# A change to a kernel

A Trainium2 kernel in raw Bass. Each change is traced through the code before it is run; then its result is given, and at the end why.

## The inputs

From the reference program:

~~~python
kernel_name = 'mk_adaln_d2_jaxref_r8_f8a209'
~~~

The reference program's inputs, by name, type and shape:

~~~text
L0_attn_x: float32 [16, 512, 128]
L0_attn_W_q: float32 [128, 128]
L0_attn_W_k: float32 [128, 128]
L0_attn_W_v: float32 [128, 128]
L0_attn_W_o: float32 [128, 128]
L0_attn_W_down_kv: float32 [128, 32]
L0_attn_W_up_k: float32 [32, 128]
L0_attn_W_up_v: float32 [32, 128]
L0_ffn_router_w: float32 [8, 128]
L0_ffn_router_b: float32 [8]
L0_ffn_lang_w: float32 [4, 128]
L0_ffn_lang_b: float32 [4]
L0_ffn_w1: float32 [8, 128, 512]
L0_ffn_b1: float32 [8, 512]
L0_ffn_w2: float32 [8, 512, 128]
L0_ffn_b2: float32 [8, 128]
L0_c: float32 [16, 128]
L0_wmod: float32 [128, 768]
L1_attn_w_qkv: float32 [128, 384]
L1_attn_w_out: float32 [128, 128]
L1_ffn_router_w: float32 [128, 8]
L1_ffn_router_b: float32 [8]
L1_ffn_w1: float32 [8, 128, 1024]
L1_ffn_b1: float32 [8, 1024]
L1_ffn_w2: float32 [8, 512, 128]
L1_ffn_b2: float32 [8, 128]
L1_c: float32 [16, 128]
L1_wmod: float32 [128, 768]
~~~

## The kernel

This version passes the check below. Parts that the changes do not touch are left out, as marked.

~~~python
from contextlib import ExitStack
import numpy as np
import concourse.bass as bass
from concourse import mybir
F32 = mybir.dt.float32
BF16 = mybir.dt.bfloat16
ALU = mybir.AluOpType
ACT = mybir.ActivationFunctionType
AX = mybir.AxisListType
P = 128
NB, S, D = 16, 512, 128
NH, HD = 16, 8
# ... lines 13 to 26 left out
def constants():
# ... lines 28 to 32 left out
    rows = np.stack([q_behind, q_before, k_behind, k_before]).astype(np.float32)
# ... lines 34 to 36 left out
    ident = np.eye(P, dtype=np.float32)
# ... lines 38 to 42 left out
    head = (np.arange(P)[:, None] // HD % 4 == np.arange(4)[None, :]).astype(np.float32)
# ... lines 44 to 51 left out
    def sem(name):
        taken.append(nc.alloc_semaphore(name=prefix + name))
        return taken[-1]
# ... lines 55 to 59 left out
def modulation(nc, cT, wmod, cols, gates, shifts):
    with ExitStack() as ctx:
        sb = lambda n, s, d=F32: ctx.enter_context(nc.sbuf_tensor(n, s, d))
        sem = semaphores_of(nc, ctx, "mo_")
# ... lines 64 to 74 left out
        loaded, expd, dve, mm_cols, mm_gates, stored = (sem("mod_" + n) for n in
# ... lines 76 to 134 left out
def decayed_attention(nc, x, xo, cols, gates, w_q, w_k, w_v, w_o, w_down, w_up_k, w_up_v, k_rows, k_late, k_ident):
    with ExitStack() as ctx:
        sb = lambda n, s, d=F32: ctx.enter_context(nc.sbuf_tensor(n, s, d))
        ps = lambda n, s: ctx.enter_context(nc.psum_tensor(n, s, F32))
        sem = semaphores_of(nc, ctx, "da_")
        ident = sb("ident", [P, P])
        identb = sb("identb", [P, P], BF16)
        late = sb("late", [P, 2 * S - P])
        rows = sb("rows", [P, 4, S])
# ... lines 144 to 183 left out
        pmisc = ps("pmisc", [P, S])
        const_in = sem("const_in")
        turned = sem("turned")
        cleared = sem("cleared")
# ... lines 188 to 205 left out
        misc_full = sem("misc_full")
        misc_free = sem("misc_free")
# ... lines 208 to 217 left out
        recip = sem("recip")
        otok_ready = sem("otok_ready")
        oT_ready = sem("oT_ready")
        gated = sem("gated")
        xout_ready = sem("xout_ready")
# ... lines 223 to 258 left out
        with nc.Block() as block:
# ... lines 260 to 265 left out
                def hold(s, v):
                    sp.wait_ge(s, v)
                    sp.sem_inc(tick["sp"], 1)
# ... lines 269 to 318 left out
                def hold(s, v):
                    pe.wait_ge(s, v)
                    pe.sem_inc(tick["pe"], 1)
# ... lines 322 to 496 left out
            def _(act):
                def hold(s, v):
                    act.wait_ge(s, v)
                    act.sem_inc(tick["act"], 1)
                def normalise(p, par):
# ... lines 502 to 504 left out
                    for c in range(NC):
                        last = nc.scalar.activation(xn[:, c, :], xin[par][:, c, :], ACT.Identity,
                                                    bias=nmr[:, c:c + 1], scale=rstd[:, c:c + 1])
                    last.then_inc(xn_ready, 1)
                def modulate(p, par, n):
                    hold(misc_full, n + 1)
                    nc.scalar.activation(hT[:], pmisc[:], ACT.Identity, bias=mcol[par][:, 0:1],
                                         scale=mcol[par][:, 1:2]).then_inc(misc_free, 1)
# ... lines 513 to 553 left out
                nc.scalar.activation(wq_turned[:].rearrange("p (d h) -> p d h", d=HD),
                                     wq[:].rearrange("p (h d) -> p d h", d=HD), ACT.Copy).then_inc(turned, 1)
                nc.scalar.activation(wup_turned[:].rearrange("p (d h) -> p d h", d=HD),
                                     wup[:, 0, :].rearrange("p (h d) -> p d h", d=HD), ACT.Copy).then_inc(turned, 1)
                def after(s_from, value, s_to):
                    hold(s_from, value)
                    act.sem_inc(s_to, 1)
# ... lines 561 to 571 left out
                def values(b, par, n):
                    hold(misc_full, n + 1)
                    nc.scalar.activation(vx[par][:, :, :, 0:HD], pmisc[:].rearrange("p (c h d) -> p c h d", c=NC, h=NH),
                                         ACT.Copy).then_inc(misc_free, 1)
# ... lines 576 to 632 left out
            def _(dve):
                def hold(s, v):
                    dve.wait_ge(s, v)
                    dve.sem_inc(tick["dve"], 1)
                for par in range(2):
                    nc.vector.memset(vx[par][:, :, :, HD:HD + 1], 1.0).then_inc(cleared, 1)
                    nc.vector.memset(vx[par][:, :, :, HD + 1:], 0.0)
                    nc.vector.memset(stack_kb[par][0:KMAX, :, :], 0.0)
                    nc.vector.memset(stack_kb[par][KMAX:P, :, :], 1.0).then_inc(cleared, 1)
                    nc.vector.memset(stack_ka[par][0:KMAX, :, :], 0.0)
                    nc.vector.memset(stack_ka[par][KMAX:P, :, :], 1.0).then_inc(cleared, 1)
                nc.vector.memset(half[:], -0.5)
                nc.vector.memset(pot[:], 0.0).then_inc(cleared, 1)
                dve.wait_ge(const_in, 160)
                def statistics(p, par, nth):
# ... lines 648 to 658 left out
                    nc.vector.tensor_scalar(mv[:, :, 1], mv[:, :, 1], LN_EPS, None, ALU.add).then_inc(stats, 1)
                def shift(p):
                    hold(rstd_ready, p + 1)
                    nc.vector.scalar_tensor_tensor(out=nmr[:], in0=mv[:, :, 0], scalar=-1.0, in1=rstd[:],
                                                   op0=ALU.mult, op1=ALU.mult).then_inc(nmr_ready, 1)
                def decay(p, which, n):
# ... lines 665 to 670 left out
                    nc.vector.tensor_tensor(full[:, 1, :], pmisc[:], rows[:, 2 * which + 1, :], ALU.mult)\
                        .then_inc(misc_free, 1)
# ... lines 673 to 684 left out
                def split_maxima(unit, u):
# ... lines 686 to 688 left out
                    nc.vector.tensor_scalar(cpart[:, par, :, 0, :], c, -1.0, None, ALU.mult).then_inc(csplit, 1)
                    hold(csplit, 4 * unit + 1)
                    nc.vector.scalar_tensor_tensor(out=crest[:], in0=c, scalar=-1.0, in1=cpart[:, par, :, 0, :],
                                                   op0=ALU.mult, op1=ALU.subtract).then_inc(csplit, 1)
# ... lines 693 to 697 left out
                def normalise_heads(unit, u, n):
# ... lines 699 to 702 left out
                    nc.vector.reciprocal(rsum[:], t[:, :, :, HD]).then_inc(recip, 1)
                    hold(recip, unit + 1)
                    nc.vector.tensor_tensor(otok[:, :, 32 * u:32 * u + 32].rearrange("p c (j d) -> p c j d", j=4),
                                            t[:, :, :, 0:HD],
                                            rsum[:].unsqueeze(3).to_broadcast([P, NC, 4, HD]),
                                            ALU.mult).then_inc(misc_free, 1)
                    hold(misc_free, n + 1)
                    dve.sem_inc(otok_ready, 1)
# ... lines 711 to 713 left out
                def add_residual(b, par, nth, n):
                    hold(misc_full, n + 1)
                    hold(res_in[par], 32 * (nth + 1))
                    nc.vector.tensor_tensor(xout, pmisc[:].rearrange("p (c d) -> p c d", c=NC),
                                            gate[par][:].unsqueeze(1).to_broadcast([P, NC, D]), ALU.mult)\
                        .then_inc(misc_free, 1)
                    hold(misc_free, n + 1)
                    nc.vector.tensor_tensor(xout, xout, xres[par][:], ALU.add).then_inc(xout_ready, 1)
# ... lines 722 to 771 left out
            def _(pool):
                def hold(s, v):
                    pool.wait_ge(s, v)
                    pool.sem_inc(tick["pool"], 1)
# ... lines 776 to 797 left out
                pool.wait_ge(cleared, 7)
# ... lines 799 to 823 left out
                                remainder(b + 2, 1)
                            if f == 15:
                                low(b + 2, 1)
# ... lines 827 to 832 stand in the diff
    def __init__(self, eng, sem, tick):
        self.eng, self.sem, self.tick, self.base, self.count = eng, sem, tick, 0, 0
    def start(self, base):
# ... lines 836 to 841 left out
def pairs(eng, body, n):
    body(0)
    with eng.Fori(1, n) as i:
        body(eng.snap(i))
def later(i):
    return not isinstance(i, int) or i > 0
def route(nc, name, x, shifts, w_router, biases, k_ident, k_prefix, k_iota, k_base, k_row, xs, pos_out, weight_out, cnt_out,
          top):
    nl = w_router.shape[1]
    with ExitStack() as ctx:
        sb = lambda n, s, d=F32: ctx.enter_context(nc.sbuf_tensor(f"{name}_{n}", s, d))
        ps = lambda n, s: ctx.enter_context(nc.psum_tensor(f"{name}_{n}", s, F32))
        sem = semaphores_of(nc, ctx, name + "_")
        U32 = mybir.dt.uint32
        ident = sb("ident", [P, P])
        before = sb("before", [P, P])
        ones = sb("ones", [P, P])
        wr = sb("wr", [P, nl])
        bias = sb("bias", [P, nl])
# ... lines 861 to 881 left out
        both = sb("both", [P, NC, NE])
# ... lines 883 to 893 left out
        const_in, cleared, x_in, x_used, h_ready, hT_full, hT_ready, log_full, exp_in, exp_out, hot_ready, pre_full, \
            pos_ready, stats, rstd_ready, chain_s, tail_ready, cnt_saved = (
                sem(n) for n in ("const_in", "cleared", "x_in", "x_used", "h_ready", "hT_full", "hT_ready",
# ... lines 897 to 904 left out
        with nc.Block() as block:
            @block.sync
            def _(sp):
                def hold(s, v):
                    sp.wait_ge(s, v)
                    sp.sem_inc(tick["sp"], 1)
# ... lines 911 to 916 left out
                for bvec in biases:
                    n = bvec.shape[0]
                    sp.dma_start(bias[:, o:o + n], bvec.unsqueeze(0).to_broadcast([P, n])).then_inc(const_in, 16)
                    o += n
                sp.wait_ge(cleared, 1)
# ... lines 922 to 924 left out
                with sp.Fori(0, NB) as b:
# ... lines 926 to 928 left out
                    sp.dma_start(shift[:], shifts[b].unsqueeze(0).to_broadcast([P, 2, D])).then_inc(x_in, 16)
# ... lines 930 to 932 left out
                sp.wait_ge(zeroed, 16 * (NE * TILE // P))
            @block.tensor
            def _(pe):
                def hold(s, v):
                    pe.wait_ge(s, v)
                    pe.sem_inc(tick["pe"], 1)
                pe.wait_ge(const_in, 16 * (6 + len(biases)))
                pe.wait_ge(cleared, 1)
# ... lines 941 to 964 left out
            def _(act):
                def hold(s, v):
                    act.wait_ge(s, v)
                    act.sem_inc(tick["act"], 1)
                with act.Fori(0, NB) as b:
                    b = act.snap(b)
                    hold(hT_full, b + 1)
                    nc.scalar.activation(hT[:], ph[:], ACT.Copy).then_inc(hT_ready, 1)
# ... lines 973 to 978 left out
            def _(dve):
                def hold(s, v):
                    dve.wait_ge(s, v)
                    dve.sem_inc(tick["dve"], 1)
# ... lines 983 to 986 left out
                nc.vector.memset(half[:], -0.5).then_inc(cleared, 1)
# ... lines 988 to 1000 left out
                def batch(b, i, par):
# ... lines 1002 to 1009 left out
                    nc.vector.tensor_scalar(mv[:, :, 1], mv[:, :, 1], LN_EPS, None, ALU.add).then_inc(stats, 1)
# ... lines 1011 to 1072 left out
                def pair(i):
                    for par in range(2):
                        batch(2 * i + par, i, par)
                        assert chain.count == CHAIN, (chain.count, CHAIN)
# ... lines 1077 to 1084 left out
            def _(pool):
                def hold(s, v):
                    pool.wait_ge(s, v)
                    pool.sem_inc(tick["pool"], 1)
                pool.wait_ge(cleared, 1)
# ... lines 1090 to 1113 left out
                pool.wait_ge(zeroed2, 16 * NE * (TILE // P))
# ... lines 1115 to 1121 left out
def experts(nc, name, xs, ys, cnt, w1, b1T, w2, b2, k_ident, k_tiles, glu, top):
    NT = top * NB * S // TILE + NE
    NJ = HID // P
    with ExitStack() as ctx:
        sb = lambda n, s, d=F32: ctx.enter_context(nc.sbuf_tensor(f"{name}_{n}", s, d))
        ps = lambda n, s: ctx.enter_context(nc.psum_tensor(f"{name}_{n}", s, F32))
        sem = semaphores_of(nc, ctx, name + "_")
        I32 = mybir.dt.int32
        ident = sb("ident", [P, P])
        ids = sb("ids", [1, NT])
        cn = sb("cn", [1, NE])
        cni = sb("cni", [1, NE], I32)
        cnt_t = sb("cnt_t", [1, NE])
        cum = sb("cum", [1, NE])
        hit = sb("hit", [1, 2, NE, NT])
        who = sb("who", [1, NT])
# ... lines 1138 to 1159 stand in the diff
        with nc.Block() as block:
            @block.sync
            def _(sp):
                def hold(s, v):
                    sp.wait_ge(s, v)
                    sp.sem_inc(tick["sp"], 1)
                sp.dma_start(ident[:], k_ident).then_inc(const_in, 16)
# ... lines 1167 to 1177 stand in the diff
                        sp.dma_start(xt[par][:], xs[bass.ds(row, TILE), :].rearrange("(c p) d -> p c d", p=P))\
                            .then_inc(loaded[par], 16)
                        sp.dma_start(w1s[par][:], w1[ex]).then_inc(loaded[par], 16)
                        sp.dma_start(b1s[par][:], b1T[ex]).then_inc(loaded[par], 16)
                        sp.dma_start(w2s[par][:], w2[ex].rearrange("(j p) d -> p j d", p=P)).then_inc(loaded[par], 16)
                        sp.dma_start(b2s[par][:], b2[ex].unsqueeze(0).to_broadcast([P, D])).then_inc(loaded[par], 16)
            @block.tensor
            def _(pe):
                def hold(s, v):
                    pe.wait_ge(s, v)
# ... lines 1188 to 1246 stand in the diff
                    dve.wait_ge(s, v)
                    dve.sem_inc(tick["dve"], 1)
                chain = Chain(dve, chain_s, tick["dve"])
                chain.start(0)
                dve.wait_ge(const_in, 48)
                tiles_before(nc, chain, cn, cni, cnt_t, cum)
                for e in range(NE):
                    nc.vector.tensor_scalar(hit[:, 0, e, :], ids[:], cum[:, e:e + 1], None, ALU.is_ge)
                    last = nc.vector.tensor_scalar(hit[:, 1, e, :], ids[:], cum[:, e:e + 1], cnt_t[:, e:e + 1], ALU.is_ge,
                                                   ALU.mult)
                chain(last)
                nc.vector.tensor_reduce(who[:], hit[:, 0].rearrange("p e t -> p t e"), AX.X, ALU.add)
                chain(nc.vector.tensor_reduce(first[:], hit[:, 1].rearrange("p e t -> p t e"), AX.X, ALU.add))
                chain(nc.vector.tensor_tensor(rowf[:], ids[:], first[:], ALU.subtract))
                chain(nc.vector.tensor_scalar(rowf[:], rowf[:], float(TILE), None, ALU.mult))
                chain(nc.vector.scalar_tensor_tensor(out=rowf[:], in0=who[:], scalar=float(REGION), in1=rowf[:],
# ... lines 1263 to 1291 stand in the diff
                    pool.wait_ge(s, v)
                    pool.sem_inc(tick["pool"], 1)
                pool.wait_ge(planned, 1)
                with pool.Fori(0, NT // 2) as i:
# ... lines 1296 to 1302 stand in the diff
                    pool.wait_ge(stored[par], 16 * (NT // 2))
def combine(nc, name, x, xo, ys, pos_in, weight_in, cnt, gates, k_iota, k_base, top):
    with ExitStack() as ctx:
        sb = lambda n, s, d=F32: ctx.enter_context(nc.sbuf_tensor(f"{name}_{n}", s, d))
        sem = semaphores_of(nc, ctx, name + "_")
# ... lines 1308 to 1319 left out
        add = sb("add", [P, NC, top])
# ... lines 1321 to 1325 left out
        loaded, pos_in_s, gathered, stored = ([sem(f"{n}{i}") for i in range(2)]
# ... lines 1327 to 1329 left out
        LOADS = 16 * (2 + (top == 2))
        with nc.Block() as block:
            @block.sync
            def _(sp):
                def hold(s, v):
                    sp.wait_ge(s, v)
                    sp.sem_inc(tick["sp"], 1)
                sp.dma_start(iota[:], k_iota.unsqueeze(0).to_broadcast([P, NC, NE])).then_inc(const_in, 16)
                sp.dma_start(base[:], k_base.unsqueeze(0).to_broadcast([P, NE])).then_inc(const_in, 16)
                sp.dma_start(cn[:], cnt[0].unsqueeze(0).to_broadcast([P, NE])).then_inc(const_in, 16)
                sp.sem_inc(done, 2)
                with sp.Fori(0, NB // 2) as i:
                    i = sp.snap(i)
                    for par in range(2):
# ... lines 1344 to 1346 left out
                        sp.dma_start(xin[par][:], x[b].rearrange("(c p) d -> p c d", p=P)).then_inc(loaded[par], 16)
                        sp.dma_start(gate[par][:], gates[b].unsqueeze(0).to_broadcast([P, D])).then_inc(loaded[par], 16)
                        if top == 2:
                            sp.dma_start(wts[par][:], weight_in[b]).then_inc(loaded[par], 16)
            @block.gpsimd
            def _(pool):
                def hold(s, v):
                    pool.wait_ge(s, v)
                    pool.sem_inc(tick["pool"], 1)
# ... lines 1356 to 1366 left out
            def _(dve):
                def hold(s, v):
                    dve.wait_ge(s, v)
                    dve.sem_inc(tick["dve"], 1)
                chain = Chain(dve, chain_s, tick["dve"])
                for par in range(2):
                    dve.sem_inc(stored[par], 16)
# ... lines 1374 to 1381 left out
                with dve.Fori(0, NB // 2) as i:
                    i = dve.snap(i)
                    for par in range(2):
# ... lines 1385 to 1417 left out
                        nc.vector.tensor_tensor(out[par][:], out[par][:], xin[par][:], ALU.add).then_inc(done, 1)
            @block.scalar
            def _(act):
                def hold(s, v):
                    act.wait_ge(s, v)
                    act.sem_inc(tick["act"], 1)
                with act.Fori(0, NB // 2) as i:
                    i = act.snap(i)
                    for par in range(2):
                        hold(done, 2 * i + par + 3)
                        act.dma_start(xo[2 * i + par].rearrange("(c p) d -> p c d", p=P), out[par][:])\
                            .then_inc(stored[par], 16)
                for par in range(2):
                    act.wait_ge(stored[par], 16 * (NB // 2 + 1))
WIN = 32
# ... lines 1433 to 1436 left out
def window_attention(nc, x, xo, cols, gates, w_qkv, w_out, k_ident, k_head, k_band):
    with ExitStack() as ctx:
        sb = lambda n, s, d=F32: ctx.enter_context(nc.sbuf_tensor("wa_" + n, s, d))
        ps = lambda n, s: ctx.enter_context(nc.psum_tensor("wa_" + n, s, F32))
        sem = semaphores_of(nc, ctx, "wa_")
        ident = sb("ident", [P, P])
        head = sb("head", [P, 4])
        band = sb("band", [P, 2, BPU, 2 * WIN])
# ... lines 1445 to 1451 left out
        stat = sb("stat", [P, NC, 6])
        mv = sb("mv", [P, NC, 2])
        rstd = sb("rstd", [P, NC])
# ... lines 1455 to 1460 stand in the diff
        s = [sb(f"s{i}", [P, BPU, 2 * WIN]) for i in range(4)]
        mx = [sb(f"mx{i}", [P, BPU]) for i in range(4)]
        sm = sb("sm", [P, 2, 4, BPU])
        pT = [sb(f"pT{i}", [P, 4, P]) for i in range(2)]
# ... lines 1465 to 1467 left out
        psc = [ps(f"psc{i}", [P, BPU, 2 * WIN]) for i in range(4)]
        ptr = ps("ptr", [P, 4, P])
        pov = ps("pov", [P, 4, 4, 2, 4 * HD])
# ... lines 1471 to 1480 stand in the diff
        tick = {e: sem("tick_" + e) for e in ("pe", "dve", "act", "pool", "sp")}
        ORDER = ["T2p", "WOp", "h", "q", "k", "v0", "v1"]
        PRO = ["h", "q", "k", "v0", "v1"]
        class Body:
            def __init__(self, b, half, par, at, prev=True, nxt=True):
                self.b, self.half, self.par, self.at, self.prev, self.nxt = b, half, par, at, prev, nxt
                self.uses = [n for n in ORDER if (prev or n not in ("T2p", "WOp")) and (nxt or n in ("T2p", "WOp"))]
# ... lines 1488 to 1501 left out
        with nc.Block() as block:
            @block.sync
            def _(sp):
                def hold(s_, v):
                    sp.wait_ge(s_, v)
                    sp.sem_inc(tick["sp"], 1)
# ... lines 1508 to 1510 left out
                def load(p, par):
                    if not isinstance(p, int) or p >= 2:
                        hold(ht_ready, p - 1)
                    sp.dma_start(xin[par][:], x[p].rearrange("(c p) d -> p c d", p=P)).then_inc(loaded[par], 16)
                    sp.dma_start(mcol[par][:], cols[p]).then_inc(loaded[par], 16)
                def load_residual(p, par):
# ... lines 1517 to 1519 left out
                    sp.dma_start(gate[par][:], gates[p].unsqueeze(0).to_broadcast([P, D])).then_inc(kept[par], 16)
                def store(b, par):
                    hold(xout_ready, b + 1)
                    sp.dma_start(xo[b].rearrange("(c p) d -> p c d", p=P), xout[par][:]).then_inc(stored[par], 16)
# ... lines 1524 to 1536 left out
                for par in range(2):
                    sp.wait_ge(stored[par], 16 * (NB // 2))
            @block.tensor
            def _(pe):
                def hold(s_, v):
                    pe.wait_ge(s_, v)
                    pe.sem_inc(tick["pe"], 1)
# ... lines 1544 to 1546 left out
                def four(src, n):
# ... lines 1548 to 1550 left out
                    last.then_inc(misc_full, 1)
# ... lines 1552 to 1554 left out
                def project(p, which, n):
# ... lines 1556 to 1558 left out
                    nc.tensor.matmul(pmisc[:], wqkv[:, which * D:(which + 1) * D], hT[:, WIN:], start=True, stop=True)\
                        .then_inc(misc_full, 1)
                def values(q, n):
                    misc(n)
                    for m in range(4):
                        for w in range(2):
                            o = WIN * (2 * (4 * q + m) + w)
                            last = nc.tensor.matmul(pmisc[64 * w:64 * w + 64, m * D:(m + 1) * D], hT[:, o:o + 2 * WIN],
                                                    wqkv[:, 2 * D:3 * D], start=True, stop=True, skip_group_check=True)
                    last.then_inc(misc_full, 1)
                def scores(b, par, u):
                    n = UNITS * b + u
# ... lines 1571 to 1576 stand in the diff
                        blk = BPU * h2 + i
                        last = nc.tensor.matmul(psc[g][:, i, :], qm[par][:, blk, 4 * g:4 * g + 4].rearrange("p j q -> p (j q)"),
                                                kT[par][:, WIN * blk:WIN * blk + 2 * WIN], start=True, stop=True,
                                                skip_group_check=True)
                    last.then_inc(scored, 1)
                def turn_p(b, u):
                    n = UNITS * b + u
                    hold(exped, n + 1)
                    if not isinstance(n, int) or n >= 1:
                        hold(pT_ready, n)
                    for m in range(4):
                        last = nc.tensor.transpose(ptr[:, m, :], s[u % 4][:, 2 * m:2 * m + 2, :]
                                                   .rearrange("p b k -> p (b k)"), ident[:])
                    last.then_inc(turned, 1)
                def weigh(b, par, u):
# ... lines 1592 to 1600 left out
                    last.then_inc(weighed, 1)
                def project_out(b, n):
# ... lines 1603 to 1607 left out
                    last.then_inc(misc_full, 1)
                pe.wait_ge(const_in, 80)
                pe.wait_ge(cleared, 2)
# ... lines 1611 to 1651 left out
            def _(act):
                def hold(s_, v):
                    act.wait_ge(s_, v)
                    act.sem_inc(tick["act"], 1)
                def after(s_from, value, s_to):
                    hold(s_from, value)
                    act.sem_inc(s_to, 1)
                def normalise(p, par):
                    hold(nmr_ready, p + 1)
                    if not isinstance(p, int) or p >= 1:
                        hold(ht_ready, p)
                    for c in range(NC):
                        last = nc.scalar.activation(xn[:, c, :], xin[par][:, c, :], ACT.Identity,
                                                    bias=nmr[:, c:c + 1], scale=rstd[:, c:c + 1])
                    last.then_inc(xn_ready, 1)
                def modulate(p, par, n):
                    hold(misc_full, n + 1)
                    nc.scalar.activation(hT[:, WIN:], pmisc[:], ACT.Identity, bias=mcol[par][:, 0:1],
                                         scale=mcol[par][:, 1:2]).then_inc(misc_free, 1)
                    after(misc_free, n + 1, ht_ready)
# ... lines 1672 to 1688 stand in the diff
                        hold(misc_full, at + q + 1)
                        for w in range(2):
                            rows = slice(64 * w, 64 * w + 64)
                            last = nc.scalar.activation(vw[par][rows, 4 * q:4 * q + 4, w, :],
                                                        pmisc[rows].rearrange("p (m d) -> p m d", m=4), ACT.Copy)
                        last.then_inc(misc_free, 1)
                    after(misc_free, at + 2, kv_ready)
# ... lines 1696 to 1698 left out
                def keep_turned(b, u):
# ... lines 1700 to 1703 left out
                    nc.scalar.activation(pT[u % 2][:], ptr[:], ACT.Copy).then_inc(pT_ready, 1)
                act.wait_ge(const_in, 80)
                act.wait_ge(cleared, 2)
# ... lines 1707 to 1731 left out
                keep(oT[:], pmisc[:], at)
                after(misc_free, at + 1, oT_ready)
            @block.vector
            def _(dve):
                def hold(s_, v):
                    dve.wait_ge(s_, v)
                    dve.sem_inc(tick["dve"], 1)
                nc.vector.memset(half[:], -0.5)
                nc.vector.memset(hT[:, 0:WIN], 0.0)
                for par in range(2):
                    nc.vector.memset(kT[par][:, 0:WIN], 0.0)
# ... lines 1743 to 1748 stand in the diff
                        hold(xn_ready, p)
                    for c in range(NC):
                        last = nc.vector.bn_stats(stat[:, c, :], xin[par][:, c, :])
                    last.then_inc(stats, 1)
# ... lines 1753 to 1755 left out
                    last.then_inc(stats, 1)
                    hold(stats, 3 * p + 2)
                    nc.vector.tensor_scalar(mv[:, :, 1], mv[:, :, 1], LN_EPS, None, ALU.add).then_inc(stats, 1)
                def shift(p):
# ... lines 1760 to 1765 stand in the diff
                    if not isinstance(n, int) or n >= 4:
                        hold(turned, n - 3)
                        hold(summed, n - 3)
                    nc.vector.scalar_tensor_tensor(out=s[u % 4][:], in0=psc[u % 4][:], scalar=1.0 / float(np.sqrt(HD)),
                                                   in1=band[:, u // 4], op0=ALU.mult, op1=ALU.add).then_inc(masked, 1)
                    hold(masked, n + 1)
                    nc.vector.tensor_reduce(mx[u % 4][:], s[u % 4][:], AX.X, ALU.max)\
                        .then_inc(gated, 1)
                def total(b, u):
                    n = UNITS * b + u
                    hold(exped, n + 1)
                    if u % 4 == 0 and (not isinstance(b, int) or b >= 1):
                        hold(unpacked, 2 * b + u // 4 - 1)
                    nc.vector.tensor_reduce(sm[:, u // 4, u % 4, :], s[u % 4][:], AX.X, ALU.add).then_inc(summed, 1)
                def unpack(b, h2):
                    n = 2 * b + h2
                    hold(summed, 4 * n + 4)
                    nc.vector.reciprocal(sm[:, h2], sm[:, h2]).then_inc(recip, 1)
# ... lines 1784 to 1797 left out
                    last.then_inc(unpacked, 1)
                    if h2 == 1:
                        hold(unpacked, n + 1)
                        dve.sem_inc(otok_ready, 1)
                def residual(b, par, nth, n):
                    hold(misc_full, n + 1)
                    hold(kept[par], 32 * nth + 32)
                    if not isinstance(nth, int) or nth >= 1:
                        hold(stored[par], 16 * nth)
                    nc.vector.tensor_tensor(xout[par][:], pmisc[:].rearrange("p (c d) -> p c d", c=NC),
                                            gate[par][:].unsqueeze(1).to_broadcast([P, NC, D]), ALU.mult)\
                        .then_inc(misc_free, 1)
                    hold(misc_free, n + 1)
# ... lines 1811 to 1822 stand in the diff
                            mask(b + 1, v - UNITS)
                        total(b, u)
                        if u == 0 and k.prev:
# ... lines 1826 to 1830 left out
                        if u == 0 and k.nxt:
# ... lines 1832 to 1837 left out
            def _(pool):
                def hold(s_, v):
                    pool.wait_ge(s_, v)
                    pool.sem_inc(tick["pool"], 1)
# ... lines 1842 to 1849 left out
                nc.gpsimd.memset(qm[1][:], 0.0).then_inc(cleared, 1)
                pool.wait_ge(cleared, 2)
# ... lines 1852 to 1917 left out
~~~

## The check

Each version is built for the chip and then run in the instruction-level simulator with its race detector on. The run must end, and the outputs must be finite and agree with the reference within bounds. A version can fail by a data race, a semaphore race, a deadlock, NaN or inf, wrong values, a read of memory that it has not written, or a refusal by the build. The simulator fills memory that was never written with NaN and refuses most reads of bytes that still belong to an earlier tile.

## Change 1, to the kernel above

~~~diff
--- before.py
+++ after.py
@@ -827,6 +827,7 @@
                 batches(pool, body)
 TILE = 256
 NE = 8
+DEEP = 4
 HID = 512
 REGION = NB * S + TILE
 class Chain:
@@ -1138,22 +1139,22 @@
         first = sb("first", [1, NT])
         rowf = sb("rowf", [1, NT])
         plan = sb("plan", [1, 2, NT], I32)
-        xt = [sb(f"xt{i}", [P, 2, D]) for i in range(2)]
-        w1s = [sb(f"w1s{i}", [P, HID * (2 if glu else 1)]) for i in range(2)]
-        w2s = [sb(f"w2s{i}", [P, NJ, D]) for i in range(2)]
-        b1s = [sb(f"b1s{i}", [P, NJ * (2 if glu else 1)]) for i in range(2)]
-        b2s = [sb(f"b2s{i}", [P, D]) for i in range(2)]
+        xt = [sb(f"xt{i}", [P, 2, D]) for i in range(DEEP)]
+        w1s = [sb(f"w1s{i}", [P, HID * (2 if glu else 1)]) for i in range(DEEP)]
+        w2s = [sb(f"w2s{i}", [P, NJ, D]) for i in range(DEEP)]
+        b1s = [sb(f"b1s{i}", [P, NJ * (2 if glu else 1)]) for i in range(DEEP)]
+        b2s = [sb(f"b2s{i}", [P, D]) for i in range(DEEP)]
         xT = [sb(f"xT{i}", [P, TILE]) for i in range(2)]
         act_out = [sb(f"act_out{i}", [P, NJ, TILE]) for i in range(2)]
         sig = [sb(f"sig{i}", [P, NJ, TILE]) for i in range(2)] if glu else None
         ysb = [sb(f"ysb{i}", [P, 2, D]) for i in range(2)]
-        pT = ps("pT", [P, 2, TILE])
+        pT = [ps(f"pT{i}", [P, 512]) for i in range(2)]
         phid = [ps(f"phid{j}", [P, 2, TILE]) for j in range(NJ)]
         py = [ps(f"py{i}", [P, 512]) for i in range(2)]
         const_in, planned, chain_s, turned, xT_ready, hidden, sig_ready, act_ready, y_full, y_ready = (
             sem(n) for n in ("const_in", "planned", "chain", "turned", "xT_ready", "hidden", "sig_ready",
                              "act_ready", "y_full", "y_ready"))
-        loaded = [sem(f"loaded{i}") for i in range(2)]
+        loaded = [sem(f"loaded{i}") for i in range(DEEP)]
         stored = [sem(f"stored{i}") for i in range(2)]
         tick = {e: sem("tick_" + e) for e in ("pe", "dve", "act", "pool", "sp")}
         LOADS = 16 * 5
@@ -1167,11 +1168,11 @@
                 sp.dma_start(ids[:], k_tiles[0:NT].unsqueeze(0)).then_inc(const_in, 16)
                 sp.dma_start(cn[:], cnt).then_inc(const_in, 16)
                 sp.wait_ge(planned, 1)
-                sp.sem_inc(y_ready, 2)
-                with sp.Fori(0, NT // 2) as i:
+                sp.sem_inc(y_ready, DEEP)
+                with sp.Fori(0, NT // DEEP) as i:
                     i = sp.snap(i)
-                    for par in range(2):
-                        t = 2 * i + par
+                    for par in range(DEEP):
+                        t = DEEP * i + par
                         row = sp.value_load(plan[0:1, 0, bass.ds(t, 1)], min_val=0, max_val=(NE + 1) * REGION - TILE)
                         ex = sp.value_load(plan[0:1, 1, bass.ds(t, 1)], min_val=0, max_val=NE - 1)
                         hold(y_ready, t + 1)
@@ -1188,59 +1189,64 @@
                     pe.sem_inc(tick["pe"], 1)
                 pe.wait_ge(const_in, 48)
                 pe.sem_inc(act_ready, NJ * 2)
-                def turn(i, t, par):
-                    hold(loaded[par], LOADS * (i + 1))
-                    if par == 0:
-                        for c in range(2):
-                            last = nc.tensor.transpose(pT[:, par, c * P:(c + 1) * P], xt[par][:, c, :], ident[:])
-                    else:
-                        hold(xT_ready, t)
-                        for c in range(2):
-                            last = nc.tensor.transpose(pT[:, par, c * P:(c + 1) * P], xt[par][:, c, :], ident[:])
+                def turn(i, t, q):
+                    hold(loaded[q % DEEP], LOADS * (i + q // DEEP + 1))
+                    for c in range(2):
+                        last = nc.tensor.transpose(pT[q % 2][:, c * P:(c + 1) * P], xt[q % DEEP][:, c, :], ident[:])
                     last.then_inc(turned, 1)
-                def up(t, par):
+                def up(t, q):
                     hold(xT_ready, t + 1)
+                    w = w1s[q % DEEP]
                     for j in range(NJ):
                         hold(act_ready, NJ * (t + 1) + j + 1)
-                        last = nc.tensor.matmul(phid[j][:, 0, :], w1s[par][:, j * P:(j + 1) * P], xT[par][:],
+                        last = nc.tensor.matmul(phid[j][:, 0, :], w[:, j * P:(j + 1) * P], xT[q % 2][:],
                                                 start=True, stop=True, skip_group_check=True)
                         if glu:
                             o = HID + j * P
-                            last = nc.tensor.matmul(phid[j][:, 1, :], w1s[par][:, o:o + P], xT[par][:],
+                            last = nc.tensor.matmul(phid[j][:, 1, :], w[:, o:o + P], xT[q % 2][:],
                                                     start=True, stop=True, skip_group_check=True)
                         last.then_inc(hidden, 1)
-                def down(t, par):
+                def down(t, q):
+                    hold(y_ready, DEEP + t - 1)
                     for j in range(NJ):
                         hold(act_ready, NJ * (t + 2) + j + 1)
                         for c in range(2):
-                            last = nc.tensor.matmul(py[par][:, c * D:(c + 1) * D], act_out[par][:, j, c * P:(c + 1) * P],
-                                                    w2s[par][:, j, :], start=(j == 0 and c == 0), stop=(j == NJ - 1),
+                            last = nc.tensor.matmul(py[q % 2][:, c * D:(c + 1) * D],
+                                                    act_out[q % 2][:, j, c * P:(c + 1) * P],
+                                                    w2s[q % DEEP][:, j, :], start=(j == 0 and c == 0), stop=(j == NJ - 1),
                                                     skip_group_check=True)
                     last.then_inc(y_full, 1)
-                with pe.Fori(0, NT // 2) as i:
-                    i = pe.snap(i)
-                    for par in range(2):
-                        turn(i, 2 * i + par, par)
-                        up(2 * i + par, par)
-                    for par in range(2):
-                        down(2 * i + par, par)
+                def steps(i, end=False):
+                    for q in range(DEEP):
+                        t = DEEP * i + q
+                        if not end or q + 2 < DEEP:
+                            turn(i, t + 2, q + 2)
+                        if not end or q + 1 < DEEP:
+                            up(t + 1, q + 1)
+                        down(t, q)
+                turn(0, 0, 0)
+                up(0, 0)
+                turn(0, 1, 1)
+                with pe.Fori(0, NT // DEEP - 1) as i:
+                    steps(pe.snap(i))
+                steps(NT // DEEP - 1, True)
             @block.scalar
             def _(act):
                 def hold(s, v):
                     act.wait_ge(s, v)
                     act.sem_inc(tick["act"], 1)
-                with act.Fori(0, NT // 2) as i:
+                with act.Fori(0, NT // DEEP) as i:
                     i = act.snap(i)
-                    for par in range(2):
-                        t = 2 * i + par
+                    for q in range(DEEP):
+                        t, par = DEEP * i + q, q % 2
                         for j in range(NJ):
                             hold(hidden, NJ * t + j + 1)
                             if glu:
                                 nc.scalar.activation(sig[par][:, j, :], phid[j][:, 1, :], ACT.Sigmoid,
-                                                     bias=b1s[par][:, NJ + j:NJ + j + 1]).then_inc(sig_ready, 1)
+                                                     bias=b1s[q][:, NJ + j:NJ + j + 1]).then_inc(sig_ready, 1)
                             else:
                                 nc.scalar.activation(act_out[par][:, j, :], phid[j][:, 0, :], ACT.Gelu,
-                                                     bias=b1s[par][:, j:j + 1]).then_inc(act_ready, 1)
+                                                     bias=b1s[q][:, j:j + 1]).then_inc(act_ready, 1)
             @block.vector
             def _(dve):
                 def hold(s, v):
@@ -1263,29 +1269,37 @@
                                                      op0=ALU.mult, op1=ALU.add))
                 nc.vector.tensor_copy(plan[:, 0, :], rowf[:])
                 nc.vector.tensor_scalar(plan[:, 1, :], who[:], float(NE - 1), None, ALU.min).then_inc(planned, 1)
-                def turn(t, par):
+                def turn(t, q):
                     hold(turned, t + 1)
-                    nc.vector.tensor_copy(xT[par][:], pT[:, par, :]).then_inc(xT_ready, 1)
-                def down(i, t, par):
+                    nc.vector.tensor_copy(xT[q % 2][:], pT[q % 2][:, 0:TILE]).then_inc(xT_ready, 1)
+                def up(t, q):
+                    for j in range(NJ if glu else 0):
+                        hold(sig_ready, NJ * t + j + 1)
+                        nc.vector.scalar_tensor_tensor(out=act_out[q % 2][:, j, :], in0=phid[j][:, 0, :],
+                                                       scalar=b1s[q % DEEP][:, j:j + 1], in1=sig[q % 2][:, j, :],
+                                                       op0=ALU.add, op1=ALU.mult).then_inc(act_ready, 1)
+                def down(i, t, q):
                     hold(y_full, t + 1)
-                    if later(i):
-                        hold(stored[par], 16 * i)
-                    nc.vector.tensor_tensor(ysb[par][:], py[par][:, 0:2 * D].rearrange("p (c d) -> p c d", c=2),
-                                            b2s[par][:].unsqueeze(1).to_broadcast([P, 2, D]), ALU.add)\
+                    if later(i) or q >= 2:
+                        hold(stored[q % 2], 16 * (DEEP // 2 * i + q // 2))
+                    nc.vector.tensor_tensor(ysb[q % 2][:], py[q % 2][:, 0:2 * D].rearrange("p (c d) -> p c d", c=2),
+                                            b2s[q][:].unsqueeze(1).to_broadcast([P, 2, D]), ALU.add)\
                         .then_inc(y_ready, 1)
-                def pair(i):
-                    for par in range(2):
-                        t = 2 * i + par
-                        turn(t, par)
-                        if glu:
-                            for j in range(NJ):
-                                hold(sig_ready, NJ * t + j + 1)
-                                nc.vector.scalar_tensor_tensor(out=act_out[par][:, j, :], in0=phid[j][:, 0, :],
-                                                               scalar=b1s[par][:, j:j + 1], in1=sig[par][:, j, :],
-                                                               op0=ALU.add, op1=ALU.mult).then_inc(act_ready, 1)
-                    for par in range(2):
-                        down(i, 2 * i + par, par)
-                pairs(dve, pair, NT // 2)
+                def steps(i, end=False):
+                    for q in range(DEEP):
+                        t = DEEP * i + q
+                        if not end or q + 2 < DEEP:
+                            turn(t + 2, q + 2)
+                        if not end or q + 1 < DEEP:
+                            up(t + 1, q + 1)
+                        down(i, t, q)
+                turn(0, 0)
+                up(0, 0)
+                turn(1, 1)
+                steps(0)
+                with dve.Fori(1, NT // DEEP - 1) as i:
+                    steps(dve.snap(i))
+                steps(NT // DEEP - 1, True)
             @block.gpsimd
             def _(pool):
                 def hold(s, v):
@@ -1296,7 +1310,7 @@
                     i = pool.snap(i)
                     for par in range(2):
                         t = 2 * i + par
-                        hold(y_ready, t + 3)
+                        hold(y_ready, DEEP + t + 1)
                         pool.dma_start(ys[bass.ds(t * TILE, TILE), :].rearrange("(c p) d -> p c d", p=P), ysb[par][:])\
                             .then_inc(stored[par], 16)
                 for par in range(2):
@@ -1455,6 +1469,7 @@
         nmr = sb("nmr", [P, NC])
         xn = sb("xn", [P, NC, D])
         hT = sb("hT", [P, WIN + S])
+        qT = sb("qT", [P, S])
         qm = [sb(f"qm{i}", [P, NBLK, D // HD, WIN]) for i in range(2)]
         kT = [sb(f"kT{i}", [P, WIN + S]) for i in range(2)]
         vw = [sb(f"vw{i}", [P, NBLK // 2, 2, D]) for i in range(2)]
@@ -1471,10 +1486,10 @@
         pmisc = ps("pmisc", [P, S])
         names = ("const_in", "cleared", "stats", "rstd_ready", "nmr_ready", "xn_ready", "misc_full", "misc_free",
                  "ht_ready", "kv_ready", "scored", "masked", "lowered", "exped", "summed", "turned", "pT_ready",
-                 "weighed", "unpacked", "otok_ready", "oT_ready", "xout_ready", "recip", "gated", "q_ready")
+                 "weighed", "unpacked", "otok_ready", "oT_ready", "xout_ready", "recip", "gated", "q_ready", "qT_ready")
         (const_in, cleared, stats, rstd_ready, nmr_ready, xn_ready, misc_full, misc_free, ht_ready, kv_ready, scored,
          masked, lowered, exped, summed, turned, pT_ready, weighed, unpacked, otok_ready, oT_ready, xout_ready, recip,
-         gated, q_ready) = (sem(n) for n in names)
+         gated, q_ready, qT_ready) = (sem(n) for n in names)
         loaded = [sem(f"loaded{i}") for i in range(2)]
         kept = [sem(f"kept{i}") for i in range(2)]
         stored = [sem(f"stored{i}") for i in range(2)]
@@ -1571,6 +1586,8 @@
                     g, h2 = u % 4, u // 4
                     if u == 0:
                         hold(kv_ready, b + 1)
+                    if u < 4:
+                        hold(q_ready, 4 * b + u + 1)
                     if not isinstance(n, int) or n >= 4:
                         hold(masked, n - 3)
                     for i in range(BPU):
@@ -1672,17 +1689,12 @@
                 def keep(dst, src, n):
                     hold(misc_full, n + 1)
                     nc.scalar.activation(dst, src, ACT.Copy).then_inc(misc_free, 1)
-                def mask_q(n, par):
-                    hold(misc_full, n + 1)
-                    for g in range(4):
-                        rows = slice(32 * g, 32 * g + 32)
-                        for j in range(4):
-                            last = nc.scalar.activation(qm[par][rows, :, 4 * g + j, :],
-                                                        pmisc[rows].rearrange("p (b q) -> p b q", q=WIN),
-                                                        ACT.Copy, scale=head[rows, j:j + 1])
-                    last.then_inc(misc_free, 1)
                 def rest(p, par, at):
-                    mask_q(at + 1, par)
+                    if not isinstance(p, int) or p >= 1:
+                        hold(q_ready, 4 * p)
+                    hold(misc_full, at + 2)
+                    nc.scalar.activation(qT[:], pmisc[:], ACT.Copy).then_inc(misc_free, 1)
+                    after(misc_free, at + 2, qT_ready)
                     keep(kT[par][:, WIN:], pmisc[:], at + 2)
                 def vals(p, par, at):
                     for q in range(2):
@@ -1743,6 +1755,7 @@
                     nc.vector.memset(vw[par][:], 0.0)
                 nc.vector.memset(qm[0][:], 0.0).then_inc(cleared, 1)
                 dve.wait_ge(const_in, 80)
+                dve.wait_ge(cleared, 2)
                 def statistics(p, par, nth):
                     hold(loaded[par], 32 * nth + 32)
                     if not isinstance(p, int) or p >= 1:
@@ -1760,6 +1773,14 @@
                     hold(rstd_ready, p + 1)
                     nc.vector.scalar_tensor_tensor(out=nmr[:], in0=mv[:, :, 0], scalar=-1.0, in1=rstd[:],
                                                    op0=ALU.mult, op1=ALU.mult).then_inc(nmr_ready, 1)
+                def by_head(p, par, g):
+                    hold(qT_ready, p + 1)
+                    rows = slice(32 * g, 32 * g + 32)
+                    for j in range(4):
+                        last = nc.vector.tensor_scalar(qm[par][rows, :, 4 * g + j, :],
+                                                       qT[rows].rearrange("p (b q) -> p b q", q=WIN),
+                                                       head[rows, j:j + 1], None, ALU.mult)
+                    last.then_inc(q_ready, 1)
                 def mask(b, u):
                     n = UNITS * b + u
                     hold(scored, n + 1)
@@ -1811,12 +1832,16 @@
                     nc.vector.tensor_tensor(xout[par][:], xout[par][:], xres[par][:], ALU.add).then_inc(xout_ready, 1)
                 statistics(0, 0, 0)
                 shift(0)
+                for g in range(4):
+                    by_head(0, 0, g)
                 for u in range(AHEAD):
                     mask(0, u)
                 def body(k):
                     b, par = k.b, k.par
                     for u in range(UNITS):
                         v = u + AHEAD
+                        if k.nxt and u >= 4:
+                            by_head(b + 1, 1 - par, u - 4)
                         if v < UNITS:
                             mask(b, v)
                         elif k.nxt:
~~~

### Trace

1. The hunks in order.
- `DEEP = 4` is new.
- `experts` buffers: `xt`, `w1s`, `w2s`, `b1s`, `b2s` and `loaded` go to 4 slots. `pT` becomes two PSUM tensors of [P, 512].
- SP: pre-increments `y_ready` by 4 and loops NT//4 times over 4 slots.
- PE: skewed order `turn(t+2)`, `up(t+1)`, `down(t)`. `hold(xT_ready, t)` leaves `turn`; `down` gains `hold(y_ready, DEEP + t - 1)`.
- ACT: `b1s[q]`, `par = q % 2`.
- DVE: the same skew, with a new `stored` count.
- Pool: `hold(y_ready, DEEP + t + 1)`.
- `window_attention`: new `qT` and `qT_ready`; `scores` waits on `q_ready`; `mask_q` leaves ACT; DVE gains `wait_ge(cleared, 2)` and `by_head`.

2. Counts and space. `NT = top*16*512//256 + 8` gives 40 or 72, so 10 or 18 trips, each a whole number. PSUM per partition: 2 banks of `pT`, 4 of `phid` (2·256·4 = 2 KiB each), 2 of `py`: 8 of 8 banks, 16384 bytes, against 7 before. SBUF with glu: 4×(1024+4096+2048+32+512) = 30848 bytes, plus 2048+8192+8192+2048 and `hit` at 4608 at most, far under the limit. `qT` adds 2 KiB.

3. Meaning of the counters. After DVE `down(t)`, `y_ready` is 4+t+1. `act_ready` starts at 8, and the activation (t, j) brings it to 4t+j+9.
- SP `hold(y_ready, t + 1)` for t=4 needs 5, which is `down(0)`, the tile whose slot 0 is reloaded. That add follows `y_full` of tile 0, which follows every PE, ACT and DVE read of `xt`, `w1s`, `b1s`, `w2s` through `act_ready`. The slot is free.
- Pool at t=0 needs 5, `down(0)` done, so `ysb[0]` is written.
- PE `turn(i=0, t=4, q=4)` waits `loaded[0]` ≥ 80·2, the second fill; i=8, q=3 gives tile 37, `loaded[1]` ≥ 80·10, the tenth fill of slot 1. Both match.

4. Does PE `turn(t+2)` overwrite `pT[t%2]` while DVE copies tile t? `up(t)` holds `xT_ready` ≥ t+1, the copy of tile t, and stands earlier on PE: `up(0,0)` before `turn(2)`, `up(1)` in step 0 before `turn(3)` in step 1. That wait closes it. The other parity is now a separate bank.

5. Does DVE `turn(t+2)` overwrite `xT[t%2]` under `up(t)`? It holds `turned` ≥ t+3, attached to transposes issued after `up(t)`. The Trainium skill, "PSUM — Partial Sum Buffer", states that matmuls start and complete in program order, so `up(t)` is finished.

6. `phid` and `act_out`. `up(t)` at j holds 4t+j+5, which is activation (t−1, j), the last reader of `phid[j]`. With glu, ACT's sigmoid precedes the DVE read through `sig_ready`. `act_out[t%2]` of tile t+2 is written after `hidden` of `up(t+2)`, in step t+1, behind `down(t)` in step t. `sig[t%2]` of tile t+2 follows `up(t+2)`, which held activation (t+1, j), later on DVE than (t, j).

7. `py` and `ysb`. PE `down(2)` holds `y_ready` ≥ 5, DVE `down(0)`, the reader of `py[0]`. `down(0)` needs 3, already met by the pre-increment of 4, and `down(1)` needs 4. DVE `down` for tile 2 waits `stored[0]` ≥ 16; tile 4 waits 32; tile 39 (i=9, q=3) waits `stored[1]` ≥ 16·19, the store of tile 37. All agree with t//2.

8. Deadlock in `experts`? PE `turn(t+2)` needs load t+2, hence DVE `down(t−2)`, hence PE `down(t−2)`, two steps earlier. DVE `up(t+1)` needs PE `up(t+1)`, which needs DVE `turn(t+1)` and `up(t)` from the earlier step. In the last `steps`, turns stop at tile 39 (q=1) and ups at tile 39 (q=2). No cycle forms.

9. Semaphore race on `y_ready`? SP adds 4 after `planned`; DVE adds 1 only after loads that SP issues later, so the two sources are ordered. The new PE wait for 3 lies inside SP's single increment of 4. A wait for 3 can be met only by that increment. SP's own wait for 1 at t=0 has the same form. How the detector treats a cross-engine wait inside a bulk increment is not printed; by the definition of the check, one increment meets it.

10. `misc` counting. `mask_q(at + 1)` held `misc_full` ≥ at+2 and raised `misc_free` once. The new copy holds at+2 and raises it once. `after(misc_free, at + 2, qT_ready)` fires once that copy completes; PE's next use of `pmisc` is the "k" projection, freed by ACT itself later. No wait is lost with the removed block.

11. `q_ready` was already in `names`. Its only printed increment is `by_head`, 4 per batch; the Pool lines 1852 to 1917 are left out. ACT `hold(q_ready, 4 * p)` waits for all four reads of `qT` for batch p−1 before the overwrite. `scores` u<4 waits 4b+u+1, group g=u; units 4 to 7 reuse groups already awaited.

12. Operands of `by_head`: `qm`, `qT` and the pointer scalar `head[rows, j:j + 1]` all start at partition 32g with 32 partitions, fp32 in SBUF, one tensor input. `qT` is fully written by the copy before `qT_ready`. The values equal the old scaled copy. `dve.wait_ge(cleared, 2)` orders both `qm` memsets, DVE's and Pool's, before the first write.

13. Does `by_head(b+1, 1-par, g)` overwrite `qm[1-par]` under scores of batch b−1? DVE `mask(b, ·)` earlier held `scored` for batch b, which follows all scores of b−1 in PE order. `scores` reads all partitions but only slots 4g to 4g+3, so `by_head` for group g+1 writes disjoint bytes. The four j writes in one call are disjoint as well.

14. Deadlock in `window_attention`? At u=4 DVE blocks on `qT_ready` ≥ b+2 before `mask(b, 4+AHEAD)`. This needs ACT `rest(b+1)` to be reachable without DVE work from u≥4. In the other direction, `mask(b+1, v-UNITS)` needs `scores(b+1, g)`, which needs `by_head` g. With 8 units, g = u+AHEAD−8 must be at most u−4, so AHEAD ≤ 4; the four `s` buffers and `hold(turned, n - 3)` point to that bound. `statistics` and `shift` appear to sit at u == 0. The ACT and PE body schedules (lines 1611 to 1651, 1707 to 1731) are left out, so the place of `rest` is not settled.

15. Weighing. The printed lines show no certain fault. The riskiest new accesses are the `pT` overwrite, closed by `hold(xT_ready, t + 1)` in `up`, and the `qT` overwrite, closed by `hold(q_ready, 4 * p)`. Open points are the unseen place of `rest` (possible deadlock) and the wait for 3 on `y_ready`. The version is expected to pass.

Verdict before the run: it passes the check (chance of passing: 70 in 100).

### Result

The version passed the check.

## Why change 1 passed

A near version failed with a data race:

~~~text
PsumBankConflict: PSUM bank conflict (core 0): PE WRITE(e0_pT) and the earlier DVE READ(e0_pT) both use PSUM bank 0, partitions 0-31, and nothing orders them: the earlier instruction is DVE instruction #3613 and engine PE is only synchronized with DVE instructions through #3612.
Prior Instruction I-14833 : DVE TensorCopy out=[dt.float32@e0_xT1_set:[[256, 128], [1, 256]]] in=[dt.float32@e0_pT_set+256:[[512, 128], [1, 256]]]  update:S[e0_xT_ready]++1
[cut]
~~~

From that version to this one:

~~~diff
--- before.py
+++ after.py
@@ -1149,5 +1149,5 @@
         sig = [sb(f"sig{i}", [P, NJ, TILE]) for i in range(2)] if glu else None
         ysb = [sb(f"ysb{i}", [P, 2, D]) for i in range(2)]
-        pT = ps("pT", [P, 2, TILE])
+        pT = [ps(f"pT{i}", [P, 512]) for i in range(2)]
         phid = [ps(f"phid{j}", [P, 2, TILE]) for j in range(NJ)]
         py = [ps(f"py{i}", [P, 512]) for i in range(2)]
@@ -1193,5 +1193,5 @@
                     hold(loaded[q % DEEP], LOADS * (i + q // DEEP + 1))
                     for c in range(2):
-                        last = nc.tensor.transpose(pT[:, q % 2, c * P:(c + 1) * P], xt[q % DEEP][:, c, :], ident[:])
+                        last = nc.tensor.transpose(pT[q % 2][:, c * P:(c + 1) * P], xt[q % DEEP][:, c, :], ident[:])
                     last.then_inc(turned, 1)
                 def up(t, q):
@@ -1272,5 +1272,5 @@
                 def turn(t, q):
                     hold(turned, t + 1)
-                    nc.vector.tensor_copy(xT[q % 2][:], pT[:, q % 2, :]).then_inc(xT_ready, 1)
+                    nc.vector.tensor_copy(xT[q % 2][:], pT[q % 2][:, 0:TILE]).then_inc(xT_ready, 1)
                 def up(t, q):
                     for j in range(NJ if glu else 0):
~~~

The weakest place was `pT` in `experts`. The rule comes from the message and from the Trainium skill, "PSUM — Partial Sum Buffer": two engines in one bank and quadrant must be ordered, even at different addresses.

The near version kept `pT = ps("pT", [P, 2, TILE])`: 2·256·4 = 2048 bytes, both parities in one bank. The message names DVE's copy of parity 1 (`e0_pT_set+256` into `e0_xT1`) and a PE write to bank 0, likely tile 1's copy against `turn(2)`. PE had then passed only `hold(xT_ready, 1)` in `up(0, 0)`, which covers tile 0's copy.

The original kernel had the same single bank. There `hold(xT_ready, t)` in the odd `turn` and `hold(xT_ready, t + 1)` in `up` put each copy ahead of the next transpose. The skew issues `turn(t+2)` before `up(t+1)`, and the change also drops `hold(xT_ready, t)` from the odd `turn`; together they remove that order.

`pT = [ps(f"pT{i}", [P, 512]) for i in range(2)]` gives each parity a full bank, bringing PSUM to 2+4+2 = 8 banks. `turn(t+2)` shares a bank only with tile t's copy, which `up(t)` awaited earlier on PE. By the skill page, such a collision, where the two accesses overlap in time, raises an error and mostly corrupts the read on trn2; not run on a chip.

The trace in hindsight. The forecast was right. Step 4 decided it: it closed the same-parity reuse with `hold(xT_ready, t + 1)` in `up` and noted the separate banks, though it did not follow what one shared bank would do. Step 14 guessed 8 units and AHEAD ≤ 4 and left the place of `rest` to omitted lines; steps 2 (the values of `top`) and 11 (Pool's block) also rested on omitted lines. The result settles both open doubts for the simulator: no deadlock at `hold(qT_ready, p + 1)`, and no semaphore race at the wait for 3 on `y_ready`.

To carry over. When a change skews a pipeline or drops a wait around a double-buffered PSUM tensor, add up its bytes per partition. If both halves fit in one 2 KiB bank and share a quadrant, each PE write must be ordered after the other half's latest reader too, or each half needs its own bank.
